# A change to a kernel

A Trainium2 kernel in Tile. Each change is traced through the code before it is run; then its result is given, and at the end why.

## The inputs

From the reference program:

~~~python
kernel_name = 'mk_recurrent_d1_jaxref_r4_e15d0d'
_drawn_inputs = setup_inputs
def setup_inputs(seed: int=0):
    np.random.seed(seed)
    _w = jnp.asarray
    def _L0_attn_setup():
        import jax, jax.numpy as jnp
        import numpy as np
        import math
        N_EMBD = 256
        N_HEAD = 16
        HEAD_DIM = N_EMBD // N_HEAD
        BLOCK_SIZE = 512
        ROPE_BASE = 10000.0
        B, T = (4, 512)
        def _rope_cache(n_pos):
            theta = 1.0 / ROPE_BASE ** (jnp.arange(0, HEAD_DIM, 2, dtype=jnp.float32) / HEAD_DIM)
            idx_theta = jnp.arange(n_pos, dtype=jnp.float32)[:, None] * theta[None, :]
            return (jnp.cos(idx_theta), jnp.sin(idx_theta))
        def _apply_rope(x):
            cos, sin = _rope_cache(x.shape[1])
            cos = cos[None, :, None, :]
            sin = sin[None, :, None, :]
            xs = x.reshape(*x.shape[:-1], HEAD_DIM // 2, 2)
            x0, x1 = (xs[..., 0], xs[..., 1])
            out = jnp.stack([x0 * cos - x1 * sin, x1 * cos + x0 * sin], axis=-1)
            return out.reshape(x.shape)
        key = jax.random.key(seed)
        ks = jax.random.split(key, 5)
        x = jax.random.normal(ks[0], (B, T, N_EMBD), dtype=jnp.float32)
        s1 = 1.0 / math.sqrt(N_EMBD)
        W_attn = jax.random.uniform(ks[1], (N_EMBD, 3 * N_EMBD), jnp.float32, -s1, s1)
        b_attn = jax.random.uniform(ks[2], (3 * N_EMBD,), jnp.float32, -s1, s1)
        W_proj = jax.random.uniform(ks[3], (N_EMBD, N_EMBD), jnp.float32, -s1, s1)
        b_proj = jax.random.uniform(ks[4], (N_EMBD,), jnp.float32, -s1, s1)
        return {'x': x, 'W_attn': W_attn, 'b_attn': b_attn, 'W_proj': W_proj, 'b_proj': b_proj}
    _L0_attn_in = _L0_attn_setup()
    def _L0_ffn_setup():
        import jax, jax.numpy as jnp
        import numpy as np
        DIM = 256
        HIDDEN = 768
        SCALE = 1.0 / 127.0
        def _dequant(w_int, dtype):
            return w_int.astype(dtype) * jnp.asarray(SCALE, dtype)
        key = jax.random.key(seed)
        k_x, k_g, k_u, k_d = jax.random.split(key, 4)
        x = jax.random.normal(k_x, (4, 512, DIM), dtype=jnp.float32)
        w_gate = jax.random.randint(k_g, (HIDDEN, DIM), -127, 128, dtype=jnp.int32)
        w_up = jax.random.randint(k_u, (HIDDEN, DIM), -127, 128, dtype=jnp.int32)
        w_down = jax.random.randint(k_d, (DIM, HIDDEN), -127, 128, dtype=jnp.int32)
        return {'x': x, 'w_gate': w_gate, 'w_up': w_up, 'w_down': w_down}
    _L0_ffn_in = _L0_ffn_setup()
    _d = {'L0_attn_x': _L0_attn_in['x'], 'L0_attn_W_attn': _L0_attn_in['W_attn'], 'L0_attn_b_attn': _L0_attn_in['b_attn'], 'L0_attn_W_proj': _L0_attn_in['W_proj'], 'L0_attn_b_proj': _L0_attn_in['b_proj'], 'L0_ffn_w_gate': _L0_ffn_in['w_gate'], 'L0_ffn_w_up': _L0_ffn_in['w_up'], 'L0_ffn_w_down': _L0_ffn_in['w_down']}
    _x0 = _d['L0_attn_x']
    _d['L0_attn_x'] = jax.random.normal(jax.random.fold_in(jax.random.key(seed), 1), (8, 1024, 256), dtype=_x0.dtype)
    del _x0
    return _d
def setup_inputs(seed=0):
    import zlib
    import numpy as np
    out = dict(_drawn_inputs(seed))
    spreads = {}
    factors = {}
    for name, (base, spread) in spreads.items():
        noise = np.random.default_rng([zlib.crc32(name.encode()), seed]).standard_normal(out[name].shape)
        drawn = base * np.exp(spread * noise) if base else spread * noise
        out[name] = jnp.asarray(drawn.astype(out[name].dtype))
    for name, factor in factors.items():
        out[name] = (out[name] * factor).astype(out[name].dtype)
    return out
~~~

## The kernel

This version passes the check below. Lines that stand in the diff are not repeated here, as marked.

~~~python
from contextlib import ExitStack
import concourse.bass as bass
import concourse.tile as tile
from concourse import mybir
from concourse.bass import ts
from concourse.masks import make_identity
from concourse._compat import with_exitstack
F32 = mybir.dt.float32
F32R = mybir.dt.float32r
BF16 = mybir.dt.bfloat16
I32 = mybir.dt.int32
AF = mybir.ActivationFunctionType
ALU = mybir.AluOpType
AX = mybir.AxisListType
P = 128
HEADS = 16
HD = 16
SLOT = 32
VS = HD + 1
GROUPS = HEADS // 4
HALF = 512
PARTS = 4 * HD
ROWS = PARTS + 2
QSCALE = 1.0 / 127.0
LN_EPS = 1e-5
ROPE_BASE = 10000.0
MASKED = -1e30
@with_exitstack
def gated_block_kernel(ctx: ExitStack, tc: tile.TileContext, x, wqk, wv, bv, wp, bp, wg, wu, wd, rope, out):
    nc = tc.nc
    NB, S, C = x.shape
    NT = S // P
    CC = C // P
    HID = wg.shape[1]
    HC = HID // P
    QK = wqk.shape[1]
    QT = HALF // P
    ctx.enter_context(tc.manual_schedule())
    const = ctx.enter_context(tc.tile_pool(name="const", bufs=1))
    xpool = ctx.enter_context(tc.tile_pool(name="xpool", bufs=1))
# ... lines 41 to 64 stand in the diff
    bqk_sb = const.tile([P, QK // P], F32, name="bqk_sb")
    wv_sb = const.tile([P, CC, C], F32, name="wv_sb")
    bv_sb = const.tile([P, C], F32, name="bv_sb")
    wp_sb = const.tile([P, CC, C], F32, name="wp_sb")
    bp_sb = const.tile([P, C], F32, name="bp_sb")
# ... lines 70 to 82 stand in the diff
        cs = sp.tile([P, 2, QK // 2], F32, name="cs")
        nc.sync.dma_start(out=raw, in_=wqk.rearrange("(c p) n -> p c n", p=P))
        nc.scalar.dma_start(out=cs, in_=rope.partition_broadcast(P))
        nc.scalar.dma_start(out=wv_sb, in_=wv.rearrange("(c p) n -> p c n", p=P))
        nc.scalar.dma_start(out=bv_sb, in_=bv.partition_broadcast(P))
        ints = []
        for w, w_sb, name in ((wg, wg_sb, "wgi"), (wu, wu_sb, "wui"), (wd, wd_sb, "wdi")):
            wi = sp.tile([P, *w_sb.shape[1:]], I32, name=name)
            nc.sync.dma_start(out=wi, in_=w.rearrange("(c p) n -> p c n", p=P))
            ints.append((w_sb, wi))
        nc.scalar.dma_start(out=wp_sb, in_=wp.rearrange("(c p) n -> p c n", p=P))
        nc.scalar.dma_start(out=bp_sb, in_=bp.partition_broadcast(P))
        brow = sp.tile([P, QK], F32, name="brow")
        for c in range(CC + 1):
            src = raw[:, c, :].rearrange("p (n two) -> p n two", two=2)
            dst = (wqk_sb[:, c, :] if c < CC else brow).rearrange("p (n two) -> p n two", two=2)
            t0 = sp.tile([P, QK // 2], F32, tag="t0", name=f"t0_{c}")
            t1 = sp.tile([P, QK // 2], F32, tag="t1", name=f"t1_{c}")
            nc.vector.tensor_tensor(dst[:, :, 0], src[:, :, 0], cs[:, 0, :], ALU.mult)
            nc.vector.tensor_tensor(t0, src[:, :, 1], cs[:, 1, :], ALU.mult)
            nc.vector.tensor_tensor(dst[:, :, 0], dst[:, :, 0], t0, ALU.subtract)
# ... lines 104 to 239 stand in the diff
        def weights(self, half, kb, pair):
            lo = max(0, kb * P - half * HALF)
            pw = ps_tile(f"pw_{self.name}_{half}_{kb}_{pair}")
            for i in range(2):
# ... lines 244 to 251 stand in the diff
            e = pe.tile([P, 2, HALF], F32, tag="e", name=f"e_{self.name}_{half}_{kb}_{pair}")
            nc.scalar.activation(e[:, :, lo:], pw[:, :, lo:], AF.Exp)
            if kb * P >= half * HALF:
                nc.gpsimd.affine_select(
                    out=e[:, :, lo : lo + P],
                    in_=e[:, :, lo : lo + P],
                    pattern=[[0, 2], [1, P]],
                    compare_op=ALU.is_ge,
                    fill=0.0,
                    base=0,
# ... lines 262 to 268 stand in the diff
                self.av = ps_av.tile([P, HALF], F32, tag="av", name=f"av_{self.name}_{half}")
            for j in range(4):
# ... lines 271 to 277 stand in the diff
                )
# ... lines 279 to 411 stand in the diff
    import numpy as np
    import concourse.bacc as bacc
    from concourse.bass_utils import run_bass_kernel_spmd
    x = np.ascontiguousarray(L0_attn_x)
    W, bias = np.asarray(L0_attn_W_attn), np.asarray(L0_attn_b_attn)
    C = W.shape[0]
    wqk = np.zeros((C + P, 2 * C), np.float32)
    wqk[:C] = W[:, : 2 * C]
    wqk[C] = bias[: 2 * C]
    theta = np.float32(1.0) / np.float32(ROPE_BASE) ** (np.arange(0, HD, 2, dtype=np.float32) / np.float32(HD))
    angle = np.arange(HEADS, dtype=np.float32)[:, None] * theta[None, :]
    rope = np.zeros((2, 2, HEADS, HD // 2), np.float32)
    rope[0] = np.cos(angle)
    rope[1] = np.sin(angle)
    rope[:, 0] *= np.float32(HD**-0.5)
    arrays = {
        "x": x,
        "wqk": wqk,
        "wv": np.ascontiguousarray(W[:, 2 * C :]),
        "bv": np.ascontiguousarray(bias[2 * C :]),
        "wp": np.ascontiguousarray(L0_attn_W_proj),
        "bp": np.ascontiguousarray(L0_attn_b_proj),
        "wg": np.ascontiguousarray(np.asarray(L0_ffn_w_gate).T),
        "wu": np.ascontiguousarray(np.asarray(L0_ffn_w_up).T),
        "wd": np.ascontiguousarray(np.asarray(L0_ffn_w_down).T),
        "rope": rope.reshape(2, HEADS * HD),
    }
    nc = bacc.Bacc("TRN2", target_bir_lowering=False, num_devices=1, dynamic_dma_scratch_size=2048)
    args = [
        nc.dram_tensor(f"in_{name}", a.shape, mybir.dt.from_np(a.dtype), kind="ExternalInput").ap()
        for name, a in arrays.items()
    ]
    args.append(nc.dram_tensor("out_0", x.shape, F32, kind="ExternalOutput").ap())
    with tile.TileContext(nc) as tc:
        gated_block_kernel(tc, *args)
    r = run_bass_kernel_spmd(nc, [{f"in_{name}": a for name, a in arrays.items()}], core_ids=[0])
    return r.results[0]["out_0"]
~~~

## The check

Each version is built for the chip and then run in the instruction-level simulator with its race detector on. The run must end, and the outputs must be finite and agree with the reference within bounds. A version can fail by a data race, a semaphore race, a deadlock, NaN or inf, wrong values, a read of memory that it has not written, or a refusal by the build. The simulator fills memory that was never written with NaN and refuses most reads of bytes that still belong to an earlier tile. Tile gives a tile its slot at its first write; tiles of one tag take their slots in the order in which the code first writes them, while other ready work may be reordered; a deadlock over slots is found when the kernel is built.

## Change 1, to the kernel above

~~~diff
--- before.py
+++ after.py
@@ -41,24 +41,20 @@
     ps = ctx.enter_context(tc.tile_pool(name="ps", bufs=3, space=bass.MemoryType.PSUM))
     ps_av = ctx.enter_context(tc.tile_pool(name="ps_av", bufs=2, space=bass.MemoryType.PSUM))
     dram = ctx.enter_context(tc.tile_pool(name="dram", bufs=2, space=bass.MemoryType.DRAM))
-    def ps_tile(name):
-        return ps.tile([P, 2, HALF], F32, tag="ps", name=name)
-    def load_x(b):
-        t = xpool.tile([P, NT, C], F32, tag="x", name=f"x_{b}")
-        nc.sync.dma_start(out=t, in_=x[b].rearrange("(t p) d -> p t d", p=P))
-        return t
-    xs = {0: load_x(0)}
     ident = const.tile([P, P], F32, name="ident")
     make_identity(nc, ident)
-    ident_b = const.tile([P, P], BF16, name="ident_b")
-    make_identity(nc, ident_b)
-    mask_q = const.tile([P, P], BF16, name="mask_q")
+    mask_q = const.tile([P, S], BF16, name="mask_q")
     nc.gpsimd.memset(mask_q, 0.0)
     nc.gpsimd.affine_select(
-        out=mask_q, in_=mask_q, pattern=[[-1, P]], compare_op=ALU.is_ge, fill=MASKED, base=0, channel_multiplier=1
+        out=mask_q[:, S - P :],
+        in_=mask_q[:, S - P :],
+        pattern=[[-1, P]],
+        compare_op=ALU.is_ge,
+        fill=MASKED,
+        base=0,
+        channel_multiplier=1,
     )
-    eps = const.tile([P, 1], F32, name="eps")
-    nc.gpsimd.memset(eps, LN_EPS)
+    trash = const.tile([P, S], BF16, name="trash")
     one = const.tile([1, 1], F32, name="one")
     nc.gpsimd.memset(one, 1.0)
     wqk_sb = const.tile([P, CC, QK], F32, name="wqk_sb")
@@ -70,13 +66,17 @@
     wg_sb = const.tile([P, CC, HID], F32, name="wg_sb")
     wu_sb = const.tile([P, CC, HID], F32, name="wu_sb")
     wd_sb = const.tile([P, HC, C], F32, name="wd_sb")
-    v_sb = const.tile([P, NT, HEADS * VS + SLOT - VS], F32, name="v_sb")
-    nc.gpsimd.memset(v_sb, 1.0)
+    vs = []
+    for i in range(2):
+        v = const.tile([P, NT, HEADS * VS + SLOT - VS], F32, name=f"v_sb_{i}")
+        nc.gpsimd.memset(v, 1.0)
+        vs.append(v)
     stacks = []
     for i in range(2):
-        q_st = const.tile([ROWS, 4, S], F32R, name=f"q_st_{i}")
-        k_st = const.tile([ROWS, 4, S], F32R, name=f"k_st_{i}")
-        nc.gpsimd.memset(k_st[PARTS:, :, :].bitcast(F32), 1.0)
+        q_st = [const.tile([ROWS, 4, HALF], F32R, name=f"q_st_{i}_{half}") for half in range(2)]
+        k_st = [const.tile([ROWS, 4, HALF], F32R, name=f"k_st_{i}_{half}") for half in range(2)]
+        for t in k_st:
+            nc.gpsimd.memset(t[PARTS:, :, :].bitcast(F32), 1.0)
         stacks.append((q_st, k_st))
     with tc.tile_pool(name="setup", bufs=1) as sp:
         raw = sp.tile([P, CC + 1, QK], F32, name="raw")
@@ -104,136 +104,288 @@
             nc.gpsimd.tensor_tensor(dst[:, :, 1], src[:, :, 1], cs[:, 0, :], ALU.mult)
             nc.gpsimd.tensor_tensor(t1, src[:, :, 0], cs[:, 1, :], ALU.mult)
             nc.gpsimd.tensor_tensor(dst[:, :, 1], dst[:, :, 1], t1, ALU.add)
-        pb = ps_tile("pb")
+        pb = ps.tile([P, 2, HALF], F32, tag="ps", name="pb")
         for i in range(QK // P):
             nc.tensor.matmul(pb[:, 0, i : i + 1], brow[0:1, ts(i, P)], one, start=True, stop=True)
         nc.vector.tensor_copy(bqk_sb, pb[:, 0, : QK // P])
         for w_sb, wi in ints:
             nc.vector.tensor_copy(w_sb, wi)
+        for t in (wp_sb, bp_sb):
+            nc.vector.tensor_scalar(t, t, QSCALE / 2, None, ALU.mult)
     p1 = ctx.enter_context(tc.tile_pool(name="p1", bufs=1))
     p2 = ctx.enter_context(tc.tile_pool(name="p2", bufs=2))
-    p3 = ctx.enter_context(tc.tile_pool(name="p3", bufs=3))
     pe = ctx.enter_context(tc.tile_pool(name="pe", bufs=6))
-    def layer_norm(b):
-        xt = xs[b]
-        mv = p2.tile([P, NT, 2], F32, tag="mv", name=f"mv_{b}")
-        for t in range(NT):
+    later = []
+    allocated = [0]
+    def flush(age=0):
+        while later and allocated[0] - later[0][0] >= age:
+            later.pop(0)[1]()
+    def ps_tile(name):
+        flush(2)
+        allocated[0] += 1
+        return ps.tile([P, 2, HALF], F32, tag="ps", name=name)
+    def defer(work):
+        later.append((allocated[0], work))
+    def load_x(b):
+        t = xpool.tile([P, NT, C], F32, tag="x", name=f"x_{b}")
+        nc.sync.dma_start(out=t, in_=x[b].rearrange("(t p) d -> p t d", p=P))
+        xs[b] = t
+    def norm_steps(b):
+        stats = {}
+        def one(t):
+            if t == 0:
+                stats["mv"] = p2.tile([P, NT, 2], F32, tag="mv", name=f"mv_{b}")
             st = p2.tile([P, 6], F32, tag="st", name=f"st_{b}_{t}")
-            nc.vector.bn_stats(out=st, in_=xt[:, t, :])
-            nc.vector.bn_aggr(out=mv[:, t, :], in_=st)
-        rstd = p2.tile([P, NT], F32, tag="rstd", name=f"rstd_{b}")
-        nc.scalar.activation(rstd, mv[:, :, 1], AF.Sqrt, bias=eps)
-        nc.vector.reciprocal(rstd, rstd)
-        for t in range(NT):
-            nc.vector.tensor_scalar(
-                xt[:, t, :], xt[:, t, :], mv[:, t, 0:1], rstd[:, t : t + 1], ALU.subtract, ALU.mult
-            )
-    def project_in(b):
-        xn = xs[b]
-        xnT = p1.tile([P, CC, S], F32, tag="xnT", name=f"xnT_{b}")
-        for c in range(CC):
-            pt = ps_tile(f"pxt_{b}_{c}")
+            nc.vector.bn_stats(out=st, in_=xs[b][:, t, :])
+            nc.vector.bn_aggr(out=stats["mv"][:, t, :], in_=st)
+        def root():
+            var = p2.tile([P, NT], F32, tag="var", name=f"var_{b}")
+            rstd = p2.tile([P, NT], F32, tag="rstd", name=f"rstd_{b}")
+            t = p2.tile([P, NT], F32, tag="newton", name=f"newton_{b}")
+            nc.vector.tensor_scalar(var, stats["mv"][:, :, 1], LN_EPS, None, ALU.add)
+            nc.vector.tensor_scalar(rstd.bitcast(I32), var.bitcast(I32), -0.5, float(0x5F3759DF), ALU.mult, ALU.add)
+            for _ in range(4):
+                nc.vector.tensor_tensor(t, rstd, rstd, ALU.mult)
+                nc.vector.scalar_tensor_tensor(t, t, -0.5, var, ALU.mult, ALU.mult)
+                nc.vector.scalar_tensor_tensor(rstd, t, 1.5, rstd, ALU.add, ALU.mult)
+            for i in range(NT):
+                nc.gpsimd.tensor_scalar(
+                    xs[b][:, i, :],
+                    xs[b][:, i, :],
+                    stats["mv"][:, i, 0:1],
+                    rstd[:, i : i + 1],
+                    ALU.subtract,
+                    ALU.mult,
+                )
+        return [lambda t=t: one(t) for t in range(NT)] + [root]
+    QU = S // 4
+    PIECE = 4 * HALF / 2.4e3
+    class Batch:
+        def __init__(self, b):
+            self.b = b
+            self.hs = {}
+        def transposes(self, c):
+            if c == 0:
+                self.xnT = p2.tile([P, CC, S], F32, tag="xnT", name=f"xnT_{self.b}")
+            pt = ps_tile(f"pxt_{self.b}_{c}")
             for t in range(NT):
-                nc.tensor.transpose(pt[:, t // QT, ts(t % QT, P)], xn[:, t, ts(c, P)], ident)
-            nc.scalar.copy(xnT[:, c, :], pt.rearrange("p a n -> p (a n)"))
-        qk = dram.tile([2, 2, HEADS, HD, S], F32, tag="qk", name=f"qk_{b}")
-        for n in range(HEADS * HD // P):
-            for which in range(2):
-                i = which * (QK // 2 // P) + n
-                pt = ps_tile(f"pqk_{b}_{i}")
-                for c in range(CC):
-                    for h in range(2):
-                        nc.tensor.matmul(
-                            pt[:, h, :],
-                            wqk_sb[:, c, ts(i, P)],
-                            xnT[:, c, ts(h, HALF)],
-                            start=(c == 0),
-                            stop=(c == CC - 1),
-                        )
-                flat = pt.rearrange("p a n -> p (a n)")
-                high = p2.tile([P, S], F32R, tag="high", name=f"high_{b}_{i}")
-                low = p2.tile([P, S], F32R, tag="low", name=f"low_{b}_{i}")
-                nc.scalar.activation(high, flat, AF.Identity, bias=bqk_sb[:, i : i + 1])
+                nc.tensor.transpose(pt[:, t // QT, ts(t % QT, P)], xs[self.b][:, t, ts(c, P)], ident)
+            nc.scalar.copy(self.xnT[:, c, :], pt.rearrange("p a n -> p (a n)"))
+        def project_qk(self, n, which, half):
+            b = self.b
+            if (n, which, half) == (0, 0, 0):
+                self.qk = dram.tile([2, 2, HEADS, HD, S], F32, tag="qk", name=f"qk_{b}")
+            i = which * (QK // 2 // P) + n
+            pt = ps_tile(f"pqk_{b}_{i}_{half}")
+            for c in range(CC):
+                nc.tensor.matmul(
+                    pt[:, 0, :],
+                    wqk_sb[:, c, ts(i, P)],
+                    self.xnT[:, c, ts(half, HALF)],
+                    start=(c == 0),
+                    stop=(c == CC - 1),
+                )
+            high = p2.tile([P, HALF], F32R, tag="high", name=f"high_{b}_{i}_{half}")
+            nc.scalar.activation(high, pt[:, 0, :], AF.Identity, bias=bqk_sb[:, i : i + 1])
+            def rest():
+                low = p2.tile([P, HALF], F32R, tag="low", name=f"low_{b}_{i}_{half}")
                 nc.vector.scalar_tensor_tensor(
-                    low, flat, bqk_sb[:, i : i + 1], high.bitcast(F32), ALU.add, ALU.subtract
+                    low, pt[:, 0, :], bqk_sb[:, i : i + 1], high.bitcast(F32), ALU.add, ALU.subtract
                 )
                 for part, t in enumerate((high, low)):
                     nc.sync.dma_start(
-                        out=qk[which, part, ts(n, P // HD)].rearrange("h d s -> (h d) s"), in_=t.bitcast(F32)
+                        out=self.qk[which, part, ts(n, P // HD), :, ts(half, HALF)].rearrange("h d s -> (h d) s"),
+                        in_=t.bitcast(F32),
                     )
-        for t2 in range(NT // 2):
+            defer(rest)
+        def project_v(self, t2):
+            b = self.b
+            if t2 == 0:
+                self.v = vs[b % 2]
             pt = ps_tile(f"pv_{b}_{t2}")
             for i in range(2):
                 for c in range(CC):
                     nc.tensor.matmul(
                         pt[:, i, :C],
-                        xnT[:, c, ts(2 * t2 + i, P)],
+                        self.xnT[:, c, ts(2 * t2 + i, P)],
                         wv_sb[:, c, :],
                         start=(c == 0),
                         stop=(c == CC - 1),
                     )
-            nc.vector.tensor_tensor(
-                v_sb[:, ts(t2, 2), : HEADS * VS].rearrange("p t (h s) -> p t h s", s=VS)[:, :, :, :HD],
-                pt[:, :, :C].rearrange("p t (h d) -> p t h d", d=HD),
-                bv_sb.rearrange("p (h d) -> p h d", d=HD)[:, None, :, :].to_broadcast([P, 2, HEADS, HD]),
-                ALU.add,
+            defer(
+                lambda: nc.vector.tensor_tensor(
+                    self.v[:, ts(t2, 2), : HEADS * VS].rearrange("p t (h s) -> p t h s", s=VS)[:, :, :, :HD],
+                    pt[:, :, :C].rearrange("p t (h d) -> p t h d", d=HD),
+                    bv_sb.rearrange("p (h d) -> p h d", d=HD)[:, None, :, :].to_broadcast([P, 2, HEADS, HD]),
+                    ALU.add,
+                )
             )
-        return xnT, qk
+        def project_in(self):
+            pieces = [(0.9, lambda c=c: self.transposes(c)) for c in range(CC)]
+            for n in range(HEADS * HD // P):
+                for which in range(2):
+                    for half in range(2):
+                        pieces.append((2 * PIECE, lambda a=(n, which, half): self.project_qk(*a)))
+            pieces += [(2 * PIECE, lambda t2=t2: self.project_v(t2)) for t2 in range(NT // 2)]
+            return pieces
+        def hidden(self, quarter, hc):
+            b = self.b
+            pt = ps_tile(f"pf_{b}_{quarter}_{hc}")
+            for i, w in ((0, wg_sb), (1, wu_sb)):
+                for c in range(CC):
+                    nc.tensor.matmul(
+                        pt[:, i, :QU],
+                        w[:, c, ts(hc, P)],
+                        self.xnT[:, c, ts(quarter, QU)],
+                        start=(c == 0),
+                        stop=(c == CC - 1),
+                    )
+            th = p2.tile([P, QU], F32, tag="th", name=f"th_{b}_{quarter}_{hc}")
+            nc.scalar.activation(th, pt[:, 0, :QU], AF.Tanh, scale=QSCALE / 2)
+            def rest():
+                h = p1.tile([P, QU], F32, tag="h", name=f"h_{b}_{quarter}_{hc}", bufs=HC + 2)
+                nc.vector.scalar_tensor_tensor(th, th, 1.0, pt[:, 0, :QU], ALU.add, ALU.mult)
+                nc.vector.scalar_tensor_tensor(h, pt[:, 1, :QU], QSCALE * QSCALE / 2, th, ALU.mult, ALU.mult)
+                self.hs[quarter, hc] = h
+            defer(rest)
+        def down(self, t):
+            b = self.b
+            if t == 0:
+                self.gate = p1.tile([P, NT, C], F32, tag="gate", name=f"gate_{b}")
+            quarter, i = t // 2, t % 2
+            pt = ps_tile(f"pd_{b}_{t}")
+            for hc in range(HC):
+                nc.tensor.matmul(
+                    pt[:, 0, :C],
+                    self.hs[quarter, hc][:, ts(i, P)],
+                    wd_sb[:, hc, :],
+                    start=(hc == 0),
+                    stop=(hc == HC - 1),
+                )
+            th = p2.tile([P, C], F32, tag="th", name=f"tg_{b}_{t}")
+            nc.scalar.activation(th, pt[:, 0, :C], AF.Tanh, scale=QSCALE / 2)
+            defer(
+                lambda: nc.vector.scalar_tensor_tensor(
+                    self.gate[:, t, :], th, 1.0, pt[:, 0, :C], ALU.add, ALU.mult
+                )
+            )
+        def feed_forward(self):
+            pieces = []
+            downs = []
+            for quarter in range(4):
+                for hc in range(HC):
+                    pieces.append((2 * PIECE, lambda a=(quarter, hc): self.hidden(*a)))
+                    if hc == 1:
+                        pieces += downs
+                        downs = []
+                downs += [(3 * PIECE, lambda t=2 * quarter + i: self.down(t)) for i in range(2)]
+            return pieces + downs
+        def transpose_y(self, half):
+            b = self.b
+            py = ps_tile(f"pyt_{b}_{half}")
+            for c in range(CC):
+                for i in range(QT):
+                    nc.tensor.transpose(py[:, c, ts(i, P)], self.y[half][:, i, ts(c, P)], ident)
+            yT = p1.tile([P, CC, HALF], F32, tag="yT", name=f"yT_{b}_{half}", bufs=2)
+            nc.scalar.copy(yT, py)
+            self.yT[half] = yT
+            res = p2.tile([P, QT, C], F32, tag="res", name=f"res_{b}_{half}")
+            nc.sync.dma_start(out=res, in_=x[b, ts(half, HALF), :].rearrange("(t p) d -> p t d", p=P))
+            self.res[half] = res
+        def project_out(self, t2):
+            b = self.b
+            half, at = t2 // 2, 2 * (t2 % 2)
+            pt = ps_tile(f"po_{b}_{t2}")
+            for i in range(2):
+                for c in range(CC):
+                    nc.tensor.matmul(
+                        pt[:, i, :C],
+                        self.yT[half][:, c, ts(at + i, P)],
+                        wp_sb[:, c, :],
+                        start=(c == 0),
+                        stop=(c == CC - 1),
+                    )
+            def rest():
+                res = self.res[half]
+                o = p1.tile([P, 2, C], F32, tag="o", name=f"o_{b}_{t2}")
+                nc.vector.tensor_tensor(
+                    o, pt[:, :, :C], bp_sb[:, None, :].to_broadcast([P, 2, C]), ALU.add
+                )
+                nc.gpsimd.tensor_tensor(o, o, self.gate[:, ts(t2, 2), :], ALU.mult)
+                nc.gpsimd.tensor_tensor(res[:, at : at + 2, :], res[:, at : at + 2, :], o, ALU.add)
+            defer(rest)
+        def store(self, half):
+            nc.sync.dma_start(
+                out=out[self.b, ts(half, HALF), :].rearrange("(t p) d -> p t d", p=P), in_=self.res[half]
+            )
+        def project(self):
+            self.yT, self.res = {}, {}
+            pieces = [(0.9, lambda half=half: self.transpose_y(half)) for half in range(2)]
+            pieces += [(2 * PIECE, lambda t2=t2: self.project_out(t2)) for t2 in range(NT // 2)]
+            return pieces
     class Group:
-        def __init__(self, b, g, qk):
-            self.name = f"{b}_{g}"
-            self.g = g
-            self.q_st, self.k_st = stacks[(b * GROUPS + g) % 2]
-            heads = ts(g, 4)
-            nc.gpsimd.memset(self.q_st[PARTS:, :, :].bitcast(F32), 0.0)
+        def __init__(self, batch, g):
+            self.batch, self.g = batch, g
+            self.name = f"{batch.b}_{g}"
+            self.q_st, self.k_st = stacks[(batch.b * GROUPS + g) % 2]
+            self.top = p2.tile([P, NT, 4], F32, tag="top", name=f"top_{self.name}")
+            self.av = None
+        def load(self, which, half):
+            st = (self.q_st, self.k_st)[which][half]
             for part in range(2):
                 for copy in range(2):
-                    for st, which, block in ((self.q_st, 0, 2 * part + copy), (self.k_st, 1, 2 * copy + part)):
-                        nc.sync.dma_start(
-                            out=st[ts(block, HD), :, :].bitcast(F32),
-                            in_=qk[which, part, heads].rearrange("h d s -> d h s"),
-                        )
-            self.top = p2.tile([P, NT, 4], F32, tag="top", name=f"top_{self.name}")
-            self.av = None
+                    block = 2 * copy + part if which else 2 * part + copy
+                    nc.sync.dma_start(
+                        out=st[ts(block, HD), :, :].bitcast(F32),
+                        in_=self.batch.qk[which, part, ts(self.g, 4), :, ts(half, HALF)].rearrange("h d s -> d h s"),
+                    )
         def maxima_units(self):
             return [(qt, j) for qt in range(NT) for j in range(0, 4, 2 if qt < QT else 1)]
         def maxima(self, qt, j):
+            half, at = qt // QT, ts(qt % QT, P)
             n = (qt + 1) * P
             pm = ps_tile(f"pm_{self.name}_{qt}_{j}")
-            cols = n if qt < QT else n // 2
             for i in range(2):
-                head, at = (j + i, 0) if qt < QT else (j, i * cols)
-                diagonal = qt < QT or i == 1
+                head = j if half else j + i
+                cols = n - half * HALF if i == half or not half else HALF
                 nc.tensor.matmul(
                     pm[:, i, :cols],
-                    self.q_st[:, head, ts(qt, P)],
-                    self.k_st[:, head, at : at + cols],
+                    self.q_st[half][:PARTS, head, at],
+                    self.k_st[i if half else 0][:PARTS, head, :cols],
                     start=True,
-                    stop=not diagonal,
-                )
-                if diagonal:
-                    nc.tensor.matmul(pm[:, i, cols - P : cols], ident_b, mask_q, start=False, stop=True)
-            if qt < QT:
-                nc.vector.tensor_reduce(self.top[:, qt, j : j + 2], pm[:, :, :cols], AX.X, ALU.max, negate=True)
-            else:
-                nc.vector.tensor_reduce(self.top[:, qt, j : j + 1], pm[:, :, :cols], AX.XY, ALU.max, negate=True)
+                    stop=True,
+                )
+            for head, scores in (
+                [(j, pm.rearrange("p a n -> p (a n)")[:, :n])] if half else [(j + i, pm[:, i, :n]) for i in range(2)]
+            ):
+                nc.vector.tensor_tensor_reduce(
+                    trash[:, :n],
+                    scores,
+                    mask_q[:, S - n :],
+                    1.0,
+                    MASKED,
+                    ALU.add,
+                    ALU.max,
+                    self.top[:, qt, head : head + 1],
+                )
+            flush()
         def shift_queries(self, half):
             here = ts(half, QT)
             parts = p2.tile([P, QT, 2, 4], F32R, tag="parts", name=f"parts_{self.name}_{half}")
-            nc.vector.tensor_copy(parts[:, :, 0, :], self.top[:, here, :])
-            nc.vector.tensor_tensor(
-                parts[:, :, 1, :], self.top[:, here, :], parts[:, :, 0, :].bitcast(F32), ALU.subtract
+            nc.vector.tensor_scalar(parts[:, :, 0, :], self.top[:, here, :], -1.0, None, ALU.mult)
+            nc.vector.scalar_tensor_tensor(
+                parts[:, :, 1, :], self.top[:, here, :], -1.0, parts[:, :, 0, :].bitcast(F32), ALU.mult, ALU.subtract
             )
             pt = ps_av.tile([P, HALF], F32, tag="av", name=f"pq_{self.name}_{half}")
             for i in range(QT):
                 nc.tensor.transpose(
                     pt[:8, ts(i, P)], parts[:, i].rearrange("p r h -> p (r h)").bitcast(F32), ident
                 )
-            rows = p2.tile([8, HALF], F32, tag="rows", name=f"rows_{self.name}_{half}")
-            nc.vector.tensor_copy(rows, pt[:8, :])
+            rows = p1.tile([8, HALF], F32, tag="rows", name=f"rows_{self.name}_{half}")
+            nc.scalar.copy(rows, pt[:8, :])
             for r in range(2):
                 nc.sync.dma_start(
-                    out=self.q_st[PARTS + r : PARTS + r + 1, :, ts(half, HALF)].bitcast(F32), in_=rows[ts(r, 4), :]
+                    out=self.q_st[half][PARTS + r : PARTS + r + 1, :, :].bitcast(F32), in_=rows[ts(r, 4), :]
                 )
         def weight_steps(self):
             return [(half, kb) for half in range(2) for kb in range((half + 1) * QT)]
@@ -244,8 +396,8 @@
                 head = 2 * pair + i
                 nc.tensor.matmul(
                     pw[:, i, lo:],
-                    self.k_st[:, head, ts(kb, P)],
-                    self.q_st[:, head, half * HALF + lo : (half + 1) * HALF],
+                    self.k_st[kb // QT][:, head, ts(kb % QT, P)],
+                    self.q_st[half][:, head, lo:],
                     start=True,
                     stop=True,
                 )
@@ -262,7 +414,7 @@
                     channel_multiplier=-1,
                 )
             return e
-        def values(self, y, half, kb, es):
+        def values(self, half, kb, es):
             lo = max(0, kb * P - half * HALF)
             last = (half + 1) * QT - 1
             if kb == 0:
@@ -271,7 +423,7 @@
                 at = (4 * self.g + j) * VS
                 nc.tensor.matmul(
                     self.av[ts(j, SLOT), lo:],
-                    v_sb[:, kb, at : at + SLOT],
+                    self.batch.v[:, kb, at : at + SLOT],
                     es[j // 2][:, j % 2, lo:],
                     start=(kb == 0),
                     stop=(kb == last),
@@ -279,133 +431,138 @@
             if kb != last:
                 return None
             avs = p2.tile([P, HALF], F32, tag="avs", name=f"avs_{self.name}_{half}")
-            nc.vector.tensor_copy(avs, self.av)
-            return lambda: self.finish(y, half, avs)
-        def finish(self, y, half, avs):
+            nc.scalar.copy(avs, self.av)
+            return lambda: self.finish(half, avs)
+        def finish(self, half, avs):
+            if self.g == 0:
+                self.batch.y = getattr(self.batch, "y", {})
+                self.batch.y[half] = p2.tile([P, QT, C], F32, tag="y", name=f"y_{self.batch.b}_{half}")
             pt = ps_av.tile([P, QT, 4, SLOT], F32, tag="av", name=f"py_{self.name}_{half}")
             for i in range(QT):
                 nc.tensor.transpose(pt[:, i].rearrange("p h s -> p (h s)"), avs[:, ts(i, P)], ident)
             rec = p2.tile([P, QT, 4], F32, tag="rec", name=f"rec_{self.name}_{half}")
             nc.vector.reciprocal(rec, pt[:, :, :, HD])
             nc.vector.tensor_tensor(
-                y[:, ts(half, QT), ts(self.g, 4 * HD)].rearrange("p t (h d) -> p t h d", d=HD),
+                self.batch.y[half][:, :, ts(self.g, 4 * HD)].rearrange("p t (h d) -> p t h d", d=HD),
                 pt[:, :, :, :HD],
                 rec[:, :, :, None].to_broadcast([P, QT, 4, HD]),
                 ALU.mult,
             )
-    MAXIMA = (0, 0, 2, 2, 3, 3, 3, 3, 3, 3, 2, 0)
-    def attention(b, group, qk):
-        y = p1.tile([P, NT, C], F32, tag="y", name=f"y_{b}")
-        waiting, endings = [], []
-        def add_values(count):
-            for _ in range(count):
-                of, half, kb, es = waiting.pop(0)
-                ending = of.values(y, half, kb, es)
-                if ending:
-                    endings.append(ending)
+    STEPS = 3 * QT
+    MAXIMA = (3, 3, 2, 1, 1, 2, 2, 2, 2, 2, 2, 2)
+    waiting, endings = [], []
+    def add_values(count):
+        for _ in range(count):
+            of, half, kb, es = waiting.pop(0)
+            ending = of.values(half, kb, es)
+            if ending:
+                endings.append(ending)
+    def attention(groups, at, fill, vector):
+        group = groups[at]
+        after = groups[at + 1] if at + 1 < len(groups) else None
+        loaded = groups[at + 2] if at + 2 < len(groups) else None
+        units = after.maxima_units() if after else []
+        for n, (half, kb) in enumerate(group.weight_steps()):
+            now = units[: MAXIMA[n]]
+            units = units[MAXIMA[n] :]
+            if n == 5 and after:
+                after.shift_queries(0)
+            es = [group.weights(half, kb, 0)]
+            if now:
+                after.maxima(*now.pop(0))
+            es.append(group.weights(half, kb, 1))
+            fill(n)
+            while now:
+                after.maxima(*now.pop(0))
+            flush()
+            if n == 1:
+                group.shift_queries(1)
+            if endings:
+                endings.pop(0)()
+            waiting.append((group, half, kb, es))
+            if len(waiting) == 3:
+                add_values(2)
+            if vector:
+                vector.pop(0)()
+            if loaded:
+                if n == QT - 1:
+                    loaded.load(0, 0)
+                elif n == 2 * QT - 1:
+                    loaded.load(1, 0)
+                elif n == STEPS - 1:
+                    loaded.load(0, 1)
+                    loaded.load(1, 1)
+    def run(pieces):
+        for _, piece in pieces:
+            piece()
+    xs = {}
+    batches = [Batch(b) for b in range(NB)]
+    groups = [None] * (NB * GROUPS)
+    def open_group(i):
+        if i < len(groups):
+            groups[i] = Group(batches[i // GROUPS], i % GROUPS)
+    load_x(0)
+    for work in norm_steps(0):
+        work()
+    run(batches[0].project_in())
+    flush()
+    load_x(1)
+    for i in range(2):
+        open_group(i)
+        for half in range(2):
+            for which in range(2):
+                groups[i].load(which, half)
+    rest = batches[0].feed_forward()
+    run(rest[:8])
+    rest = rest[8:]
+    units = groups[0].maxima_units()
+    for n, unit in enumerate(units):
+        groups[0].maxima(*unit)
+        if n % 4 == 3:
+            run(rest[:1])
+            rest = rest[1:]
+        if n == 12:
+            groups[0].shift_queries(0)
+    flush()
+    vector = norm_steps(1)
+    for work in vector:
+        work()
+    stored = []
+    for b in range(NB):
+        fillers = batches[b + 1].project_in() if b + 1 < NB else []
+        fillers += rest if b == 0 else batches[b].feed_forward()
+        if b:
+            fillers[4:4] = batches[b - 1].project()
+        rate = sum(us for us, _ in fillers) / (GROUPS * STEPS)
+        spent = [0.0, 0]
+        def fill(n, fillers=fillers, rate=rate, spent=spent, b=b):
+            allowed = (spent[1] + 1) * rate
+            spent[1] += 1
+            while fillers and spent[0] + fillers[0][0] / 2 <= allowed:
+                us, piece = fillers.pop(0)
+                spent[0] += us
+                piece()
+            if spent[1] == STEPS and b:
+                for half in range(2):
+                    batches[b - 1].store(half)
+            if spent[1] == STEPS + 1 and b + 2 < NB:
+                load_x(b + 2)
+                vectors.extend([lambda: None] * STEPS + norm_steps(b + 2))
+        vectors = []
         for g in range(GROUPS):
-            after, units = None, []
-            for n, (half, kb) in enumerate(group.weight_steps()):
-                if n == 1:
-                    group.shift_queries(1)
-                now = units[: MAXIMA[n]]
-                units = units[MAXIMA[n] :]
-                es = [group.weights(half, kb, 0)]
-                for unit in now[:1]:
-                    after.maxima(*unit)
-                es.append(group.weights(half, kb, 1))
-                for unit in now[1:]:
-                    after.maxima(*unit)
-                if endings:
-                    endings.pop(0)()
-                if n == 0 and g + 1 < GROUPS:
-                    after = Group(b, g + 1, qk)
-                    units = after.maxima_units()
-                if n == 8 and after is not None:
-                    after.shift_queries(0)
-                waiting.append((group, half, kb, es))
-                if len(waiting) == 3:
-                    add_values(2)
-            group = after
-        while waiting:
-            add_values(1)
-        while endings:
-            endings.pop(0)()
-        return y
-    def feed_forward(b, xnT, group):
-        gate = p1.tile([P, NT, C], F32, tag="gate", name=f"gate_{b}")
-        units = group.maxima_units()
-        QU = S // 4
-        for quarter in range(4):
-            hs = []
-            for hc in range(HC):
-                pt = ps_tile(f"pf_{b}_{quarter}_{hc}")
-                for i, w in ((0, wg_sb), (1, wu_sb)):
-                    for c in range(CC):
-                        nc.tensor.matmul(
-                            pt[:, i, :QU],
-                            w[:, c, ts(hc, P)],
-                            xnT[:, c, ts(quarter, QU)],
-                            start=(c == 0),
-                            stop=(c == CC - 1),
-                        )
-                sg = p2.tile([P, QU], F32, tag="sg", name=f"sg_{b}_{quarter}_{hc}")
-                nc.scalar.activation(sg, pt[:, 0, :QU], AF.Silu, scale=QSCALE)
-                h = p1.tile([P, QU], F32, tag="h", name=f"h_{b}_{quarter}_{hc}", bufs=HC + 2)
-                nc.vector.scalar_tensor_tensor(h, pt[:, 1, :QU], QSCALE, sg, ALU.mult, ALU.mult)
-                hs.append(h)
-                if quarter:
-                    group.maxima(*units.pop(0))
-            for i in range(QU // P):
-                t = quarter * (QU // P) + i
-                pt = ps_tile(f"pd_{b}_{t}")
-                for hc in range(HC):
-                    nc.tensor.matmul(
-                        pt[:, 0, :C], hs[hc][:, ts(i, P)], wd_sb[:, hc, :], start=(hc == 0), stop=(hc == HC - 1)
-                    )
-                nc.scalar.activation(gate[:, t, :], pt[:, 0, :C], AF.Silu, scale=QSCALE)
-                if quarter:
-                    group.maxima(*units.pop(0))
-            if quarter == 2:
-                group.shift_queries(0)
-        return gate
-    def project_out(b, y, gate):
-        for half in range(2):
-            rows = x[b, ts(half, HALF), :].rearrange("(t p) d -> p t d", p=P)
-            res = p2.tile([P, QT, C], F32, tag="res", name=f"res_{b}_{half}")
-            nc.sync.dma_start(out=res, in_=rows)
-            py = ps_tile(f"pyt_{b}_{half}")
-            for c in range(CC):
-                for i in range(QT):
-                    nc.tensor.transpose(py[:, c, ts(i, P)], y[:, half * QT + i, ts(c, P)], ident)
-            yT = p2.tile([P, CC, HALF], F32, tag="yT", name=f"yT_{b}_{half}")
-            nc.scalar.copy(yT, py)
-            for i in range(QT):
-                t = half * QT + i
-                pt = ps_tile(f"po_{b}_{t}")
-                for c in range(CC):
-                    nc.tensor.matmul(
-                        pt[:, 0, :C], yT[:, c, ts(i, P)], wp_sb[:, c, :], start=(c == 0), stop=(c == CC - 1)
-                    )
-                o = p3.tile([P, C], F32, tag="o", name=f"o_{b}_{t}")
-                nc.vector.tensor_tensor(o, pt[:, 0, :C], bp_sb, ALU.add)
-                nc.gpsimd.tensor_tensor(o, o, gate[:, t, :], ALU.mult)
-                nc.gpsimd.tensor_tensor(res[:, i, :], res[:, i, :], o, ALU.add)
-            nc.sync.dma_start(out=out[b, ts(half, HALF), :].rearrange("(t p) d -> p t d", p=P), in_=res)
-    layer_norm(0)
-    done = None
-    for b in range(NB):
-        xnT, qk = project_in(b)
-        group = Group(b, 0, qk)
-        if done is not None:
-            project_out(*done)
-        if b + 1 < NB:
-            xs[b + 1] = load_x(b + 1)
-        gate = feed_forward(b, xnT, group)
-        if b + 1 < NB:
-            layer_norm(b + 1)
-        done = b, attention(b, group, qk), gate
-    project_out(*done)
+            i = b * GROUPS + g
+            open_group(i + 2)
+            attention(groups, i, fill, vectors)
+            groups[i] = None
+        run(fillers)
+    while waiting:
+        add_values(1)
+    while endings:
+        endings.pop(0)()
+    run(batches[-1].project())
+    flush()
+    for half in range(2):
+        batches[-1].store(half)
 def kernel(
     L0_attn_x, L0_attn_W_attn, L0_attn_b_attn, L0_attn_W_proj, L0_attn_b_proj, L0_ffn_w_gate, L0_ffn_w_up, L0_ffn_w_down
 ):
~~~

### Trace

1. Hunks in order.
- Masks: `mask_q` becomes [P, S] BF16, `trash` [P, S] is new; `eps`, `ident_b` and the early `load_x` go.
- `v_sb` becomes `vs` (two); each stack splits into halves [ROWS, 4, HALF].
- `wp_sb`, `bp_sb` are scaled by QSCALE/2; `p3` goes; `flush` and `defer` are new.
- Layer norm uses an integer-seeded Newton root. `Batch` splits the work into pieces. tags `xnT`, `high`, `low`, `th`, `h`, `gate`, `yT`, `res`, `o`, `y`.
- `Group`: loads by half, maxima by `tensor_tensor_reduce`, q rows no longer zeroed.
- The driver interleaves pieces with attention, and `waiting` runs across batches.

2. Space, per partition.
- const: ident 512, mask and trash 4096, `one` and bqk 64, wqk 4096, wv/bv/wp/bp 6144, wg/wu/wd 18432, vs 2 x 9184 = 18368, stacks 8 x 8192 = 65536. Sum 117248.
- x 8192. p1: h 8192, gate 8192, yT 8192, o 2048, rows 2048 = 28672.
- p2, two of each: xnT 8192, high, low and avs 6144, th 1024, res 4096, y 4096, small tiles 512 = 24064, so 48128.
- pe 6 x 4096 = 24576. Total 226816.
The Trainium skill gives 224 KiB active, 229376; the kernel asks for `dynamic_dma_scratch_size=2048`, leaving about 227,200. It fits by about 350 bytes. The usual 16 KiB carveout would not fit, but the old version already totals about 217024, above 208 KiB, and built. The setup pool (30720) closes before p1 opens. PSUM: 3 x 2 banks + 2 = 8.

3. Are the q rows at PARTS read before a write? `maxima` now reads `[:PARTS]` on both operands, so the removed memset is not needed there. `weights` reads all 66 rows. Group 0's half 0 is written by `shift_queries(0)` at n == 12, after its 8 units of qt < 4. Later groups get it at n == 5, after MAXIMA 3+3+2+1+1 = 10 units, at least 8. Half 1 comes at n == 1 of its own attention, before n = 4. MAXIMA sums to 24; units are 4 x 2 + 4 x 4 = 24. All of `top` is written by then.

4. Stack reuse: group i+2 takes group i's tiles. `load(0, 0)` at n = 3 follows the last half-0 weights (n = 0..3). `load(1, 0)` at n = 7 follows kb 0..3 of half 1 (n = 4..7). Both half-1 loads come at n = 11. Group i's maxima ran one attention earlier. No overwrite precedes a read in code order, so Tile's tracking orders them.

5. Maxima: qt = 7, n = 1024: i = 0 gives 512 columns of `k_st[0]`, i = 1 gives 512 of `k_st[1]`. qt = 4: 512 and 128. qt = 0: 128 each for two heads. `mask_q[:, S - n :]` puts the masked block on the last P columns, the diagonal. Only `scores` is in PSUM, as the VectorE limit of one PSUM tensor input asks. `trash` is BF16 but the accumulator goes to F32 `top`, and the reduction is a max; whether the builder objects to the BF16 elementwise result is not printed. `top` is now positive, and `shift_queries` multiplies by -1 in both parts, so the shift is the same.

6. Root: seed is 0x5F3759DF - bits/2 through fp32. The Trainium skill says integer operands are converted and exact only below 2^24; rounding here costs tens of units in the seed's low bits. `t = -0.5*r*r*var`, `r = (t+1.5)*r`, four times, converges. Values are right.

7. Scales: gate = (tanh+1)*pd lacks QSCALE/2, which `wp_sb` and `bp_sb` now carry. h has QSCALE²/2 times u(1+tanh)g. Both equal the silu forms.

8. Does `down` find `self.hs`, set only in a deferred `rest`? Downs of quarters 0..2 follow two hiddens of the next quarter, so `flush(2)` in `ps_tile` has run hidden(q, 5). Down(6) follows hidden(3, 5) directly; a lookup in the same `fill` would fail. Pieces run at ceil(midpoint / rate). PIECE = 0.8533; the midpoints are T-5.973 and T-3.84.
- b = 0: six further pieces have run, T = 58.12, rate 1.211: steps 44 and 45.
- b = 1..6: T = 92.35, rate 1.924: steps 45 and 47.
- b = 7: T = 70.07, rate 1.460: steps 44 and 46.
Each step ends in `flush()`, so the key exists.

9. Slots against deferral. `high` and `th` have two slots, yet three consecutive pieces write n, n+1, n+2 before `rest` n is emitted, since `flush(2)` sees an age of only 1. Is that a cycle? ACT's write n+2 waits for `rest` n on VectorE (and, for `high`, its DMA). Those need pt n, high n or th n, and a slot of `low` or `h`; nothing ahead of them on VectorE or sync waits on write n+2. The next `ps_tile` runs `rest` n before pt n+3 takes the slot. So no cycle; it would close only if manual scheduling forced one global order, and that is not printed.

10. `h` has 8 slots: six of a quarter plus two of the next, then the downs free six. `xnT` has two: b's reads end by `run(fillers)`, before b+2 is written.

11. Next batch's inputs. Group 0 of b+1 is loaded from step 28; `project_in` ends by step 19 for b = 0 and by about 17 later, with stores flushed each step. `load_x(b + 2)` is at step 13, after the transposes of b+1 at the first steps; 12 empty and 9 norm steps end by step 33.

12. `vs[(b+1) % 2]`: two old entries of `waiting` remain at a batch's start; step 1 pops both. `project_v` comes after step 10. Reads precede.

13. `y`: last finish of b-1 is at step 2. `transpose_y` runs at steps 3 and 4 (b = 1..6), 5 and 6 (b = 7). `y_b_0` is first written by `finish` at step 6, after `fill` in that step, so both slots are free in order. For b = 7 the last `project_out` has midpoint 14.6/1.4597 = 10.002, step 11; `store` at step 12 follows its flushed `rest`. `gate` is read before the next `down(0)`.

14. `av` with two slots: at n = 1 `pq` comes beside the new av, then `py` after the copy frees one. No more than two live at once.

15. The riskiest access is `down(6)` reading `self.hs[3, 5]`, closed by the `flush()` between steps in `attention`; next is the about 350 bytes of SBUF left. The `high`/`th` slot reuse before its reader has no cycle in the engine queues. No certain fault was found; the forecast is a pass, with remaining doubt on a build refusal or a slot deadlock.

Verdict before the run: it passes the check (chance of passing: 77 in 100).

### Result

The version passed the check. It also gave the right result on a Trainium2 chip.

## Why change 1 passed

A near version deadlocked:

~~~text
DeadlockException: Deadlock detected!
Tile h_0_1_2_511 (needed by I-513, InstTensorScalarPtr from kernel.py::247) is waiting for a slot of tag 'h' of pool 'p1' (bufs=8); all of that tag's slots are held by h_0_0_0_390, h_0_0_1_400, h_0_0_2_410, h_0_0_3_420, h_0_0_4_430, h_0_0_5_440, h_0_1_0_448, h_0_1_1_451.
Tile pm_0_0_4_3_522 (needed by I-523, InstMatmult from kernel.py::349) is waiting for a slot of tag 'ps' of pool 'ps' (bufs=3); all of that tag's slots are held by pf_0_1_2_500, pm_0_0_4_1_514, pm_0_0_4_2_518.
If the tiles on a line above must be live at the same time, raise bufs= for their tag or give some of them another tag.
  line 604, in kernel: with tile.TileContext(nc) as tc:
~~~

From that version to this one (the hunks that bear on the fault; 2 others are left out):

~~~diff
--- before.py
+++ after.py
@@ -275,6 +276,7 @@
                 for hc in range(HC):
                     pieces.append((2 * PIECE, lambda a=(quarter, hc): self.hidden(*a)))
-                    if hc >= 1 and downs:
-                        pieces.append(downs.pop(0))
+                    if hc == 1:
+                        pieces += downs
+                        downs = []
                 downs += [(3 * PIECE, lambda t=2 * quarter + i: self.down(t)) for i in range(2)]
             return pieces + downs
~~~

The place most easily broken is tag `h` with `bufs=HC + 2`: eight slots, six for one quarter and two for the next. Each `down(t)` multiplies all six `h` tiles of its quarter, so none of the six is free until both downs of that quarter have read them. `if hc == 1:` with `pieces += downs` puts both downs after the second hidden of the next quarter, before the third.

The near version appended one down per hidden (`pieces.append(downs.pop(0))`), giving hidden(1,1), down(0), hidden(1,2), down(1). The message shows this state: `h_0_1_2_511` waits while the six tiles of quarter 0 and `h_0_1_0_448`, `h_0_1_1_451` hold all eight slots. The only release is down(1), which the code emits after `pm_0_0_4_3`. That tile cannot get a `ps` slot: `pf_0_1_2_500` waits for the blocked write of I-513, and the two `pm` tiles likely wait for reductions queued behind it on VectorE.

The rule comes from the code and the message: the last reader of a full tag's tile must not wait, through an engine's queue or another tag's slots, on the write that needs a slot of the tag, where no other slot of it can come free.

The trace in hindsight. Step 10 decided it: "six of a quarter plus two of the next, then the downs free six", the count that the near version breaks, though it did not quote `pieces += downs` and step 15 ranked other accesses as riskiest. Step 14 is false: "at n = 1 `pq` comes beside the new av". The new `av` is first written at n = 2, when `add_values(2)` reaches kb 0; at n = 1 `pq` stands beside `py`. Its bound of two still holds. The sums recount: 226816 bytes, about 350 spare. Step 9 rested on a guess about manual scheduling and step 5 left the BF16 `trash` result open; the run settles both, and the SBUF fit. The chip run also gave the right result.

To carry over. When producers and consumers of a tag are interleaved in a new order, count the slots at each producer and check that every consumer still reading the old tiles, not only the first, is emitted before the write that needs one of their slots, or, like the deferred `rest` of step 9, can run without waiting on that write.
